# A change to a kernel

A Trainium2 kernel in raw Bass. Each change is traced through the code before it is run; then its result is given, and at the end why.

## The inputs

From the reference program:

~~~python
kernel_name = 'mk_seq_postln_d1_jaxref_r8_635b28'
~~~

The reference program's inputs, by name, type and shape:

~~~text
L0_attn_hidden_states: float32 [4, 256, 512]
L0_attn_in_proj_w: float32 [18560, 512]
L0_attn_conv_w: float32 [10240, 1, 4]
L0_attn_conv_b: float32 [10240]
L0_attn_dt_bias: float32 [128]
L0_attn_A_log: float32 [128]
L0_attn_D: float32 [128]
L0_attn_norm_w: float32 [8192]
L0_attn_out_proj_w: float32 [512, 8192]
L0_ffn_gate_wq: int32 [1376, 512]
L0_ffn_gate_scale: float32 [1376]
L0_ffn_up_wq: int32 [1376, 512]
L0_ffn_up_scale: float32 [1376]
L0_ffn_down_wq: int32 [512, 1376]
L0_ffn_down_scale: float32 [512]
~~~

## The kernel

This version passes the check below. Parts that the changes do not touch are left out, as marked.

~~~python
from contextlib import ExitStack
import numpy as np
import concourse.bass as bass
from concourse import mybir
P = 128
F32, F32R, BF16, I32 = mybir.dt.float32, mybir.dt.float32r, mybir.dt.bfloat16, mybir.dt.int32
ALU = mybir.AluOpType
ACT = mybir.ActivationFunctionType
AX = mybir.AxisListType
BATCH, L, HID = 4, 256, 512
TOK = BATCH * L
NH, HD, NG, NST = 128, 64, 8, 128
DIN = NH * HD
TAPS = 4
EPS = 1e-5
KC = HID // P
TT = TOK // P
NBLK = DIN // P
GB = NBLK // NG
HALF = TOK // 2
SC = L + P
FFN = 1376
FB = -(-FFN // P)
LATE = 8
MASKED = -1.0e30
MG = 4
FIRST = 1
def seq_of(s):
    return 4 * s - 2
def build(nc, hid_t, hid_n, dt_pack, bc_pack, in_pack, out_pack, gu_pack, down_pack, ffn_scale,
          down_scale, s_const, v_const, causal, ident_in, out):
    g_scratch = nc.dram_tensor("g_scratch", [NG, P, BATCH * SC], F32).ap()
    cum_scratch = nc.dram_tensor("cum_scratch", [3, NH, TOK], BF16).ap()
    with ExitStack() as ctx:
        def sb(name, shape, dt=F32):
            return ctx.enter_context(nc.sbuf_tensor(name, shape, dt))
        def sem(name):
            return ctx.enter_context(nc.semaphore(name))
# ... lines 39 to 53 left out
        dt_relu, dt_e, dt_l, dt_t = (work[:, (3 + i) * TOK:(4 + i) * TOK] for i in range(4))
# ... lines 55 to 57 left out
        x_raw = acc[:, :, :].rearrange("p a b -> p (a b)").rearrange("p (k t) -> p k t", k=KC)
        dt_tok = sb("dt_tok", [P, TT, NH])
        g_sb = sb("g_sb", [P, BATCH, SC])
        s_sb = sb("s_sb", [P, 2, 2, 2, L], BF16)
        v_sb = sb("v_sb", [P, 2, 2, 2, L], BF16)
        xc = sb("xc", [P, 2, HALF])
        xs = sb("xs", [P, 2, TT, P])
        m_sb = sb("m_sb", [P, 4, SC])
        cum_parts = m_sb[:, :, :].rearrange("p a b -> p (a b)").bitcast(BF16).rearrange("p (n t) -> p n t", n=3)
        sq = sb("sq", [P, GB, P])
        dsc = sq[:, 0:HID // P, :].rearrange("p a b -> p (a b)")
        scan_ones = sq[:, 0:L // P, :].rearrange("p a b -> p (a b)")
        red = sb("red", [P, P])
        mask = sb("mask", [P, SC])
        ident = sb("ident", [P, P])
        ones = sb("ones", [P, 4])
# ... lines 74 to 76 left out
        ms = sb("ms", [P, TT])
# ... lines 78 to 83 left out
        ip = ctx.enter_context(nc.psum_tensor("ip", [P, 2, 512], F32))
        tr = ctx.enter_context(nc.psum_tensor("tr", [P, 2, 512], F32))
        df = ctx.enter_context(nc.psum_tensor("df", [P, 2, 512], F32))
        yp = ctx.enter_context(nc.psum_tensor("yp", [P, 2, 512], F32))
        SS = 448
        x_in, c_in, acc_in, g_in = [sem(f"x_in{c}") for c in range(KC)], sem("c_in"), sem("acc_in"), sem("g_in")
        raw_in = [sem("raw_in_even"), sem("raw_in_odd")]
        wo_in = [sem("wo_in_even"), sem("wo_in_odd")]
        sv_in = [sem("sv_in0"), sem("sv_in1")]
        g_stored = [sem("g_stored_even"), sem("g_stored_odd")]
        cum_stored, out_stored = sem("cum_stored"), sem("out_stored")
        pool_const, x_hi_done, x_lo_done = sem("pool_const"), sem("x_hi_done"), sem("x_lo_done")
        w_hi_done, w_lo_done, prm_done = sem("w_hi_done"), sem("w_lo_done"), sem("prm_done")
        wo_scaled = sem("wo_scaled")
        wo_hi_done, wo_lo_done = sem("wo_hi_done"), sem("wo_lo_done")
        ip_done, ip_free = sem("ip_done"), sem("ip_free")
        dt_pool = sem("dt_pool")
        dt_act, dt_dve, dt_ready, parts_done = sem("dt_act"), sem("dt_dve"), sem("dt_ready"), sem("parts_done")
        tap0_done, conv_done, tanh_done, silu_done = sem("tap0_done"), sem("conv_done"), sem("tanh_done"), sem("silu_done")
        gtanh_done = sem("gtanh_done")
        g_mm, g_evac, g_masked = sem("g_mm"), sem("g_evac"), sem("g_masked")
        tr_done, tr_free = sem("tr_done"), sem("tr_free")
        diff_done, exp_done, m_done, diag_done = sem("diff_done"), sem("exp_done"), sem("m_done"), sem("diag_done")
        y_free, y_mul = sem("y_free"), sem("y_mul")
        yhi_done, ylo_done, yt_used = sem("yhi_done"), sem("ylo_done"), sem("yt_used")
        sq_done, red_done, ss_done, ms_done, inv_done = (sem(n) for n in ("sq_done", "red_done", "ss_done", "ms_done", "inv_done"))
# ... lines 110 to 118 left out
        def late_down(n):
            return x_hi[:, n - LATE, 0:HID], x_lo[:, n - LATE, 0:HID]
        block = ctx.enter_context(nc.Block())
        def r(ap):
            return ap.bitcast(F32R)
        def bc_bank(j):
            return (ip if j < 2 else yp)[:, j % 2, :]
        def bc_act(par):
            return x_act if par else g_act
        def chunk_tile(c):
            return c // 2, 4 * (c % 2)
        @block.sync
        def _(sp):
# ... lines 132 to 134 left out
            sp.dma_start(w_raw[:, 1, :], bc_pack[0]).then_inc(raw_in[1], 16)
            sp.dma_start(dtp[:, :], dt_pack[:, HID:HID + 2]).then_inc(c_in, 16)
            sp.dma_start(mask[:, :], causal).then_inc(c_in, 16)
            sp.dma_start(ident[:, :], ident_in).then_inc(c_in, 16)
            sp.dma_start(fsc[:, :, :], ffn_scale).then_inc(c_in, 16)
            for q in range(2):
                sp.dma_start(s_sb[:, q, :, :, :], s_const).then_inc(c_in, 16)
                sp.dma_start(v_sb[:, q, :, :, :], v_const).then_inc(c_in, 16)
            def raw_free(s):
                sp.wait_ge(w_lo_done, s - 1)
                sp.wait_ge(prm_done, s - 1)
            def load_bc(s, par):
                raw_free(s)
                sp.dma_start(w_raw[:, par, :], bc_pack[s - 1]).then_inc(raw_in[par], 16)
            def load_in(k, par):
                raw_free(k + 9)
                sp.dma_start(w_raw[:, par, 0:1029], in_pack[k]).then_inc(raw_in[par], 16)
            def store_g(g, par):
                sp.wait_ge(g_masked, g * 4 + 4)
                sp.dma_start(g_scratch[g], g_stage[:, par, :, :]).then_inc(g_stored[par], 16)
# ... lines 155 to 167 left out
            sp.wait_ge(g_stored[0], 16 * 3)
            sp.dma_start(g_sb[:, :, :], g_scratch[0]).then_inc(g_in, 16)
            def load_out(k, par):
                sp.wait_ge(y_free, k * 2)
                sp.wait_ge(wo_lo_done, k * 2)
                sp.dma_start(wo_raw[:, par, :], out_pack[k]).then_inc(wo_in[par], 16)
            def load_sv(k, q):
                rows = cum_scratch[:, :, :].rearrange("n (k h) (q t) -> k q n h t", h=2, q=2)[k, q]
                sp.dma_start(v_sb[0:3, q, :, :, :], rows).then_inc(sv_in[q], 16)
                sp.dma_start(s_sb[3:6, q, :, :, :], rows).then_inc(sv_in[q], 16)
            sp.dma_start(wo_raw[:, 0, :], out_pack[0]).then_inc(wo_in[0], 16)
            sp.wait_ge(parts_done, 3)
            sp.dma_start(cum_scratch.rearrange("n h t -> h n t"), cum_parts[:, :, :]).then_inc(cum_stored, 16)
            sp.wait_ge(cum_stored, 16)
            sp.wait_ge(c_in, 16 * 8)
            load_sv(0, 0)
            load_sv(0, 1)
            store_g(6, 0)
            store_g(7, 1)
            for par in range(2):
                sp.wait_ge(g_stored[par], 16 * NG // 2)
            def one(k, par, ahead=2):
                if ahead >= 2:
                    load_in(k + 2, 1 - par)
                if ahead >= 1:
                    load_out(k + 1, 1 - par)
                    for q in range(2):
                        sp.wait_ge(diff_done, k * 8 + 4 * (q + 1))
                        load_sv(k + 1, q)
            with sp.Fori(0, NG - 1) as g:
                with sp.Fori(0, GB // 2) as pair:
                    for par in range(2):
                        one(g * GB + pair * 2 + par, par)
                sp.wait_ge(m_done, (g + 1) * (8 * GB))
                sp.dma_start(g_sb[:, :, :], g_scratch[g + 1]).then_inc(g_in, 16)
            with sp.Fori(0, GB // 2 - 1) as pair:
                for par in range(2):
# ... lines 205 to 235 left out
            def store_out(t):
                sp.wait_ge(normed, t + (TT + 1))
                sp.dma_start(out[:, t, :], acc[:, t, :]).then_inc(out_stored, 16)
# ... lines 239 to 255 left out
            def inverse_std(n):
                t = n % TT
                pool.wait_ge(ln_var, n + 1)
                pool.tensor_tensor(std_inv[:, t:t + 1], var[:, t:t + 1], neg_half[:, t:t + 1],
                                   ALU.pow).then_inc(ln_inv, 1)
# ... lines 261 to 310 left out
            def one(k, par, kk, g, ahead=True):
                pool.wait_ge(wo_hi_done, k + 1)
                pool.tensor_tensor(r(wo_lo[:, bass.ds(kk, 1), :]), wo_raw[:, par, 0:HID].unsqueeze(1),
                                   wo_hi[:, bass.ds(kk, 1), :], ALU.subtract).then_inc(wo_lo_done, 2)
                if ahead:
                    split_lo(k + 11, 1 - par, 1024, 5)
                gated(k, 0, par, kk, g)
                gated(k, 1, par, kk, g)
# ... lines 319 to 332 left out
                inverse_std(n)
        @block.scalar
        def _(act):
            act.sem_inc(exp_done, 2)
            act.sem_inc(g_evac, 2)
            act.sem_inc(fg_evac, FIRST)
            act.wait_ge(raw_in[0], 16)
# ... lines 340 to 343 left out
            def split_hi(s, par):
                act.wait_ge(raw_in[par], (s - par) * 8 + 16)
                act.wait_ge(ip_done, (s - 2) * 4 + 2)
                act.copy(r(w_hi[:, par, :]), w_raw[:, par, 0:1024]).then_inc(w_hi_done, 1)
            act.wait_ge(raw_in[1], 16)
            act.copy(r(w_hi[:, 1, :]), w_raw[:, 1, 0:1024]).then_inc(w_hi_done, 1)
            act.wait_ge(c_in, 16 * 8)
            act.activation(rate[:, :], dtp[:, 1:2], ACT.Exp).then_inc(dt_act, 1)
            for q in range(2):
                act.wait_ge(ip_done, q + 1)
                act.activation(dt_e[:, q * HALF:(q + 1) * HALF], ip[:, q, :], ACT.Abs,
                               bias=dtp[:, 0:1]).then_inc(dt_act, 1)
            act.wait_ge(dt_act, 3)
            act.activation(dt_e[:, :], dt_e[:, :], ACT.Exp, scale=-1.0).then_inc(dt_act, 1)
            def tap0(seq, c, bank, buf, col, par):
# ... lines 359 to 362 left out
            def tanh(seq, buf, dst):
                act.wait_ge(ip_free, seq + 1)
                act.activation(dst, xc[:, buf, :], ACT.Tanh).then_inc(tanh_done, 1)
# ... lines 366 to 370 left out
            def conv_bc(s, par, stage=0):
                for j in range(1, 5):
                    if stage and 2 <= j < 4:
                        stage_g(s - 2, par, j - 2, first=(stage == 1))
                    if j < 4:
                        tap0(s * 4 + (j - 2), s * 4 + (j - 4), bc_bank(j), j % 2, 5 * (j // 2), par)
                    else:
                        act.wait_ge(prm_done, s + 2)
                        tap0(s * 4 + 2, s * 4, bc_bank(0), 0, 0, 1 - par)
                    i = j - 1
                    tanh(s * 4 + (i - 2), i % 2, bc_act(par)[:, i // 2, (i % 2) * HALF:(i % 2 + 1) * HALF])
                split_hi(s + 2, par)
                if stage:
                    stage_g(s - 2, par, 2)
                    stage_g(s - 2, par, 3)
# ... lines 386 to 397 left out
            def gate_tanh(k, q, par):
                act.wait_ge(ip_done, k * 4 + (37 + q))
                act.activation(g_act[:, par, q * HALF:(q + 1) * HALF], ip[:, q, :], ACT.Tanh,
                               scale=0.5).then_inc(gtanh_done, 1)
            def x_tap0(k, q, par):
                tap0(k * 4 + (34 + q), k * 2 + (32 + q), ip[:, q, :], q, 0, 1 - par)
            def x_tanh(k, q, par):
                tanh(k * 4 + (34 + q), q, x_act[:, par, q * HALF:(q + 1) * HALF])
# ... lines 406 to 412 left out
            gate_tanh(0, 0, 0)
            gate_tanh(0, 1, 0)
            def decay(k, b, heads=(0, 1)):
                act.wait_ge(diag_done, k * 4 + (b + 1))
                for h in heads:
                    u = 2 * b + h
                    act.wait_ge(diff_done, k * 8 + (u + 1))
                    act.activation(m_sb[:, u % 4, :], df[:, u % 2, 0:SC], ACT.Exp).then_inc(exp_done, 1)
            def y_hi(g, c):
                t, b0 = chunk_tile(c)
                act.wait_ge(y_mul, g * (2 * GB) + (2 * GB + (t >= TT // 2)))
                act.wait_ge(yt_used if c % 2 == 0 else out_done, g * TT + (t + 1))
                act.copy(r(yt_hi[:, c % 2, :, :]), y_sb[:, b0:b0 + 4, t * P:(t + 1) * P]).then_inc(yhi_done, 1)
            def one(k, par, kk, g, ahead=2, last=False):
                nxt = 1 - par
                decay(k, 0)
                act.wait_ge(wo_in[par], (k - par) * 8 + 16)
                act.activation(wo_raw[:, par, 0:HID], wo_raw[:, par, 0:HID], ACT.Copy,
                               scale=wo_raw[:, par, HID:HID + 1]).then_inc(wo_scaled, 1)
                if ahead:
                    act.wait_ge(prm_done, k + 11)
                    x_tap0(k + 1, 0, nxt)
                decay(k, 1)
                act.wait_ge(wo_scaled, k + 1)
                act.wait_ge(out_done, g * TT + 1)
                act.copy(r(wo_hi[:, bass.ds(kk, 1), :]), wo_raw[:, par, 0:HID].unsqueeze(1)).then_inc(wo_hi_done, 1)
                if ahead:
                    act.wait_ge(y_mul, k * 2 + 1)
                    x_tap0(k + 1, 1, nxt)
                    x_tanh(k + 1, 0, nxt)
                decay(k, 2)
                if ahead == 2:
                    split_hi(k + 11, nxt)
                if ahead:
                    gate_tanh(k + 1, 0, nxt)
                decay(k, 3, heads=(0,))
                if ahead:
                    x_tanh(k + 1, 1, nxt)
                decay(k, 3, heads=(1,))
                if last:
                    y_hi(g, 0)
                    y_hi(g, 1)
                if ahead:
                    gate_tanh(k + 1, 1, nxt)
            def burst(g, final=False):
                def square(t):
                    act.wait_ge(red_done, g * TT + (t + 1))
                    act.activation(sq[:, :, :], y_sb[:, :, t * P:(t + 1) * P], ACT.Square).then_inc(sq_done, 1)
                square(0)
                if final:
                    gu_hi(0, 0)
                    gu_hi(1, 1)
                for t in range(TT):
                    if t + 1 < TT:
                        y_hi(g, 2 * t + 2)
                        square(t + 1)
                        y_hi(g, 2 * t + 3)
                    if final and t >= 2:
                        turned_hi(t - 2)
            def gu_hi(n, par):
# ... lines 473 to 475 left out
                else:
                    act.wait_ge(fu_done, n * 2 - 2)
                act.copy(r(w_hi[:, par, :]), w_raw[:, par, 0:1024].bitcast(I32)).then_inc(f_hi, 1)
            def turned_hi(t):
                act.wait_ge(xt_done, t + 1)
                act.copy(r(x_hi[:, :, t * P:(t + 1) * P]),
                         tr[:, t % 2, :].rearrange("p (k t) -> p k t", k=KC)).then_inc(xt_hi, 1)
            with act.Fori(0, NG - 1) as g:
                with act.Fori(0, GB // 2 - 1) as pair:
                    for par in range(2):
                        one(g * GB + pair * 2 + par, par, pair * 2 + par, g)
# ... lines 487 to 543 left out
        @block.vector
        def _(dve):
            dve.sem_inc(silu_done, 2)
            dve.sem_inc(y_free, 2)
            dve.sem_inc(out_free, 2)
            dve.sem_inc(ylo_done, FIRST)
            dve.sem_inc(ms_done, FIRST)
            dve.sem_inc(red_done, FIRST)
            dve.sem_inc(fh_done, FIRST)
            for c in range(KC):
                dve.wait_ge(x_hi_done, c + 1)
                dve.tensor_tensor(r(x_lo[:, c, :]), x_raw[:, c, :], x_hi[:, c, :], ALU.subtract).then_inc(x_lo_done, 1)
            dve.wait_ge(c_in, 16 * 8)
            for q in range(2):
                dve.wait_ge(ip_done, q + 1)
                dve.wait_ge(dt_act, q + 2)
                dve.tensor_scalar(dt_relu[:, q * HALF:(q + 1) * HALF], ip[:, q, :], dtp[:, 0:1], 0.0,
                                  ALU.add, ALU.max).then_inc(ip_free, 1)
            def tap(c, s, bank, buf, col, par):
                o = xc[:, buf, :].rearrange("p (b t) -> p b t", b=2)
                i = bank.rearrange("p (b t) -> p b t", b=2)
                if s == 1:
                    dve.wait_ge(tap0_done, c + 1)
                else:
                    dve.wait_ge(conv_done, c * 2 + (s - 1))
                dve.scalar_tensor_tensor(o[:, :, s:], i[:, :, :L - s], prm[:, par, col + 3 - s:col + 4 - s],
                                         o[:, :, s:], ALU.mult,
                                         ALU.add).then_inc(conv_done if s < TAPS - 1 else ip_free, 1)
# ... lines 572 to 574 left out
            def last_silu(s, par):
                silu(s * 4 - 1, 1, bc_act(par)[:, 1, HALF:TOK])
            def conv_bc(s, par, first=False, reciprocals=False):
                for j in range(4):
                    if reciprocals:
                        if j == 0:
                            dve.wait_ge(dt_dve, 3)
                        o = dt_t[:, j * L:(j + 1) * L]
                        dve.reciprocal(o, o).then_inc(dt_dve, 1)
                    tap(s * 4 + (j - 4), 1, bc_bank(j), j % 2, 5 * (j // 2), par)
                    if j >= 1:
                        i = j - 1
                        silu(s * 4 + (i - 4), i % 2, bc_act(par)[:, i // 2, (i % 2) * HALF:(i % 2 + 1) * HALF])
                    elif not first:
                        last_silu(s - 1, 1 - par)
                    for back in (2, 3):
                        tap(s * 4 + (j - 4), back, bc_bank(j), j % 2, 5 * (j // 2), par)
# ... lines 592 to 604 left out
            dve.wait_ge(dt_pool, 3)
            dve.wait_ge(pool_const, 2)
            for b in range(BATCH):
                dve.tensor_tensor_scan(dt_e[:, b * L:(b + 1) * L], scan_ones, dt_t[:, b * L:(b + 1) * L], 0.0,
                                       ALU.mult, ALU.add).then_inc(dt_dve, 1)
            dve.wait_ge(dt_dve, 11)
            dve.tensor_copy(cum_parts[:, 0, :], dt_e[:, :]).then_inc(parts_done, 1)
            dve.wait_ge(parts_done, 1)
            dve.tensor_tensor(dt_e[:, :], dt_e[:, :], cum_parts[:, 0, :], ALU.subtract).then_inc(dt_dve, 1)
            dve.wait_ge(dt_dve, 12)
            dve.tensor_copy(cum_parts[:, 1, :], dt_e[:, :]).then_inc(parts_done, 1)
            dve.wait_ge(parts_done, 2)
            dve.tensor_tensor(cum_parts[:, 2, :], dt_e[:, :], cum_parts[:, 1, :], ALU.subtract).then_inc(parts_done, 1)
            conv_bc(8, 0)
            def x_tap(k, q, s, par):
                tap(k * 2 + (32 + q), s, ip[:, q, :], q, 0, 1 - par)
            def x_silu(k, q, par):
                silu(k * 2 + (32 + q), q, x_act[:, par, q * HALF:(q + 1) * HALF])
            def gate(k, q, par):
                dve.wait_ge(gtanh_done, k * 2 + (q + 1))
                o = g_act[:, par, q * HALF:(q + 1) * HALF]
                dve.scalar_tensor_tensor(o, o, 1.0, ip[:, q, :], ALU.add, ALU.mult).then_inc(ip_free, 1)
            def x_times_dt(k, q, par):
                dve.wait_ge(tr_done, k * 2 + (3 + q))
                o = xs[:, par, 4 * q:4 * q + 4, :].rearrange("p t (h d) -> p t h d", h=2)
                i = tr[:, q, :].rearrange("p (t h d) -> p t h d", t=4, h=2)
                d = dt_tok[:, 4 * q:4 * q + 4, bass.ds(k * 2, 2)].unsqueeze(3).broadcast_to([P, 4, 2, HD])
                dve.tensor_tensor(o, i, d, ALU.mult).then_inc(tr_free, 1)
            for q in range(2):
                dve.wait_ge(tr_done, q + 1)
                dve.tensor_copy(dt_tok[:, 4 * q:4 * q + 4, :],
                                tr[:, q, :].rearrange("p (t h) -> p t h", t=4)).then_inc(tr_free, 1)
# ... lines 637 to 644 left out
            x_silu(0, 1, 0)
            gate(0, 0, 0)
            gate(0, 1, 0)
            dve.wait_ge(tr_free, 2)
            x_times_dt(0, 0, 0)
            x_times_dt(0, 1, 0)
            def score(k, b, h):
                u = 2 * b + h
                dve.wait_ge(exp_done, k * 8 + (u + 3))
                dve.scalar_tensor_tensor(m_sb[:, u % 4, :], m_sb[:, u % 4, :], 1.0, g_sb[:, b, :],
                                         ALU.min, ALU.mult).then_inc(m_done, 1)
            def y_skip(k, q, par):
                x = x_act[:, par, q * HALF:(q + 1) * HALF]
                dve.wait_ge(diag_done, k * 4 + (2 * q + 4))
                dve.scalar_tensor_tensor(x, x, wo_raw[:, par, HID + 1:HID + 2], yp[:, q, :],
                                         ALU.mult, ALU.add).then_inc(y_free, 1)
            def one(k, par, g, ahead=True, last=False):
                nxt = 1 - par
                dve.wait_ge(g_in, g * 16 + 16)
                score(k, 0, 0)
                score(k, 0, 1)
                for b in (1, 2):
                    if ahead:
                        x_tap(k + 1, b - 1, 1, nxt)
                        if b == 2:
                            x_silu(k + 1, 0, nxt)
                    score(k, b, 0)
                    if ahead:
                        x_tap(k + 1, b - 1, 2, nxt)
                    score(k, b, 1)
                    if ahead:
                        x_tap(k + 1, b - 1, 3, nxt)
                if ahead:
                    x_times_dt(k + 1, 0, nxt)
                score(k, 3, 0)
                dve.wait_ge(wo_in[par], (k - par) * 8 + 16)
                if last:
                    y_skip(k, 0, par)
                if ahead:
                    x_silu(k + 1, 1, nxt)
                score(k, 3, 1)
                if ahead:
                    gate(k + 1, 0, nxt)
                if not last:
                    y_skip(k, 0, par)
                    gate(k + 1, 1, nxt)
                    x_times_dt(k + 1, 1, nxt)
                    y_skip(k, 1, par)
            def burst(g, final=False):
                def rest(c):
                    t, b0 = chunk_tile(c)
                    dve.wait_ge(yhi_done, g * (2 * TT) + (c + 1))
                    dve.tensor_tensor(r(yt_lo[:, c % 2, :, :]), y_sb[:, b0:b0 + 4, t * P:(t + 1) * P],
                                      yt_hi[:, c % 2, :, :], ALU.subtract).then_inc(ylo_done, 1)
                def sum_squares(t):
                    dve.wait_ge(sq_done, g * TT + (t + 1))
                    dve.wait_ge(ss_done, g * TT + (t + 1))
                    dve.tensor_reduce(red[:, :], sq[:, :, :].rearrange("p k t -> p t k"), AX.X,
                                      ALU.add).then_inc(red_done, 1)
                rest(0)
                rest(1)
                if not final:
                    gate(g * GB + GB, 1, 0)
                sum_squares(0)
                if not final:
                    x_times_dt(g * GB + GB, 1, 0)
                y_skip(g * GB + (GB - 1), 1, 1)
                if final:
                    gu_lo(0, 0)
                    gu_lo(1, 1)
                for t in range(TT):
                    dve.wait_ge(ss_done, g * TT + (t + 2))
                    dve.tensor_scalar(ms[:, t:t + 1], df[:, 0, SS + t:SS + t + 1], 1.0 / (GB * P), 4 * EPS,
                                      ALU.mult, ALU.add).then_inc(ms_done, 1)
                    if t + 1 < TT:
                        rest(2 * t + 2)
                        sum_squares(t + 1)
                    dve.wait_ge(out_done, g * TT + (t + 2))
                    dve.wait_ge(inv_done, g * TT + (t + 1))
                    dve.scalar_tensor_tensor(acc[:, t, :], ip[:, t % 2, :], inv[:, t:t + 1], acc[:, t, :],
                                             ALU.mult, ALU.add).then_inc(out_free, 1)
                    if t + 1 < TT:
                        rest(2 * t + 3)
                    if final:
                        dve.wait_ge(out_free, (NG - 1) * TT + (t + 3))
                        moments(t)
                        if t >= 2:
                            turned_lo(t - 2)
                        normalize(t)
# ... lines 734 to 750 left out
            def gu_lo(n, par):
                dve.wait_ge(f_hi, n + 1)
                dve.tensor_tensor(r(w_lo[:, par, :]), w_raw[:, par, 0:1024].bitcast(I32), w_hi[:, par, :],
                                  ALU.subtract).then_inc(f_lo, 1)
# ... lines 755 to 831 left out
        def _(pe):
# ... lines 833 to 881 left out
            def step(g, par, of):
                of(g + 2, par, 0)
                of(g + 2, par, 1)
                group_scores(g, par, 0)
                of(g + 2, par, 2)
                group_scores(g, par, 1)
                of(g + 2, par, 3)
                group_scores(g, par, 2)
                group_scores(g, par, 3)
            with pe.Fori(0, NG // 2 - 1) as pair:
                for par in range(2):
                    step(pair * 2 + par, par, bc_unit)
            step(NG - 2, 0, bc_unit)
            pe.wait_ge(c_in, 16 * 8)
            pe.wait_ge(dt_ready, 1)
            for q in range(2):
                for t in range(4):
                    last = pe.transpose(tr[:, q, t * P:(t + 1) * P], dt_l[:, (4 * q + t) * P:(4 * q + t + 1) * P], ident[:, :])
                last.then_inc(tr_done, 1)
            step(NG - 1, 1, unit)
            def turn(k, q, par):
                pe.wait_ge(silu_done, k * 2 + (35 + q))
                pe.wait_ge(tr_free, k * 2 + (1 + q))
                for t in range(4):
                    last = pe.transpose(tr[:, q, t * P:(t + 1) * P], x_act[:, par, (4 * q + t) * P:(4 * q + t + 1) * P],
                                        ident[:, :])
                last.then_inc(tr_done, 1)
            turn(0, 0, 0)
            turn(0, 1, 0)
            pe.wait_ge(g_evac, 2 + NG * BATCH)
            def differences(k, b):
                if b % 2 == 0:
                    pe.wait_ge(sv_in[b // 2], k * 32 + 32)
                for h in range(2):
                    u = 2 * b + h
                    pe.wait_ge(exp_done, k * 8 + (u + 1))
                    s, v = s_sb[:, b // 2, h, b % 2, :], v_sb[:, b // 2, h, b % 2, :]
                    pe.matmul(df[:, u % 2, 0:L], s[:, 0:P], v, start=True, stop=True)
                    pe.matmul(df[:, u % 2, L:SC], s[:, P:L], v[:, P:L], start=True, stop=True).then_inc(diff_done, 1)
            def scan(k, b, par):
                q, o = b // 2, (b % 2) * L
                if b % 2 == 0:
                    pe.wait_ge(tr_free, k * 2 + (3 + q))
                    pe.wait_ge(y_free, k * 2 + (q + 1))
                pe.wait_ge(m_done, k * 8 + (2 * b + 2))
                for j in range(2):
                    for h in range(2):
                        cols = slice(0, L) if j == 0 else slice(L, SC)
                        last = pe.matmul(yp[h * HD:(h + 1) * HD, q, o + j * P:o + L],
                                         xs[:, par, 2 * b + j, h * HD:(h + 1) * HD],
                                         m_sb[:, (2 * b + h) % 4, cols], start=(j == 0), stop=(j == 1),
                                         skip_group_check=True)
                last.then_inc(diag_done, 1)
            def one(k, par, g, ahead=True):
                pe.wait_ge(ms_done, g * TT + 1)
                for b in range(BATCH):
                    differences(k, b)
                    if b < 2:
                        pe.wait_ge(out_free, g * TT + (b + 1))
                    if b > 0:
                        scan(k, b - 1, par)
                    if ahead:
                        unit(k + 10, par, b)
                        if b >= 2:
                            turn(k + 1, b - 2, 1 - par)
                scan(k, BATCH - 1, par)
# ... lines 948 to 954 left out
            def burst(g, read, final=False):
                pe.wait_ge(wo_lo_done, g * (2 * GB) + (2 * GB + 2))
                for c in range(2 * TT):
                    t, b0 = chunk_tile(c)
                    if c == 0:
                        pe.wait_ge(ip_free, read if final else read - 1)
                        pe.wait_ge(yhi_done, g * (2 * TT) + 1)
                    elif c == 2 and not final:
                        pe.wait_ge(ip_free, read)
                    if c > 0:
                        pe.wait_ge(ylo_done, g * (2 * TT) + (c + 2))
                    if c % 2 == 0 and t >= 2:
                        pe.wait_ge(out_free, g * TT + (t + 1))
                    if c % 2 == 1:
                        pe.wait_ge(red_done, g * TT + (t + 2))
                        pe.wait_ge(ms_done, g * TT + (t + 1))
                        pe.matmul(df[:, 0, SS + t:SS + t + 1], red[:, :], ones[:, 0:1], start=True,
                                  stop=True).then_inc(ss_done, 1)
                    parts = [(i, n) for n in range(3) for i in range(4)] if c == 0 else [(i, n) for i in range(4) for n in range(3)]
                    for i, n in parts:
                        if c == 0 and (i, n) == (0, 2):
                            pe.wait_ge(ylo_done, g * (2 * TT) + 2)
                        y, w = ((yt_hi, wo_hi), (yt_hi, wo_lo), (yt_lo, wo_hi))[n]
                        last = pe.matmul(ip[:, t % 2, :], r(y[:, c % 2, i, :]), r(w[:, b0 + i, :]),
                                         start=(c % 2 == 0 and (i, n) == (0, 0)), stop=(c % 2 == 1 and (i, n) == (3, 2)))
                    last.then_inc(yt_used if c % 2 == 0 else out_done, 1)
                    if final and c % 2 == 1 and t >= 1:
                        turn_normed(t - 1)
# ... lines 983 to 1018 left out
            def down(t, half):
                pe.wait_ge(fo_free, t + 1)
                for c in range(3):
                    nb = min(4, FB - 4 * c)
                    par = (3 * half + c) % 2
                    pe.wait_ge(h_lo, t * 3 + (c + 1))
                    pe.wait_ge(fd_lo, LATE if c < 2 else FB)
                    for i in range(nb):
                        blk = 4 * c + i
                        for n in range(3):
                            y = yt_hi if n < 2 else yt_lo
                            w = (wo_lo if n == 1 else wo_hi)[:, blk, :] if blk < LATE else late_down(blk)[n % 2]
                            last = pe.matmul(ip[:, half, :], r(y[:, par, i, :]), r(w), start=(blk == 0 and n == 0),
                                             stop=(blk == FB - 1 and n == 2))
                    if c < 2:
                        last.then_inc(h_used, 1)
                last.then_inc(fo_done, 1)
            with pe.Fori(0, TT // 2) as pair:
                for half in range(2):
                    down(pair * 2 + half, half)
def _difference_rows():
    s = np.zeros((P, L), np.float32)
    v = np.zeros((P, L), np.float32)
    s[0:3] = 1.0
    v[3:6] = -1.0
    for half in range(2):
        for n in range(P // MG):
            row = 32 * (1 + half) + n
            s[row, half * P + n * MG:half * P + (n + 1) * MG] = 1.0
            v[row, half * P:half * P + n * MG] = MASKED
    return s, v
def kernel(**inputs):
    import numpy as _np
    import concourse.bacc as _bacc
# ... lines 1053 to 1067 left out
    def padded(x):
        return _np.concatenate([x, _np.zeros((FB * P - FFN,) + x.shape[1:], x.dtype)], 0)
    def turned(x):
        return padded(x).reshape(FB, P, KC, P).transpose(0, 3, 2, 1).reshape(FB, P, HID)
    gu_pack = _np.concatenate([turned(a["L0_ffn_gate_wq"]), turned(a["L0_ffn_up_wq"])], 2)
    down_pack = padded(a["L0_ffn_down_wq"].T).reshape(FB, P, HID)
    scales = _np.stack([padded(a["L0_ffn_gate_scale"]).reshape(FB, P), padded(a["L0_ffn_up_scale"]).reshape(FB, P)])
    s_rows, v_rows = _difference_rows()
    bf16 = _np.dtype("bfloat16")
    tri = _np.triu(_np.ones((P, P), _np.float32))
    arrays = {
        "hid_t": hid.T.reshape(KC, P, TOK).transpose(1, 0, 2),
        "hid_n": hid.reshape(TT, P, HID).transpose(1, 0, 2),
        "dt_pack": dt_pack, "bc_pack": bc_pack, "in_pack": in_pack, "out_pack": out_pack,
        "gu_pack": gu_pack, "down_pack": down_pack,
        "ffn_scale": scales.transpose(2, 0, 1),
        "down_scale": a["L0_ffn_down_scale"][None, :],
        "s_const": _np.tile(s_rows, (1, 4)).astype(bf16).reshape(P, 2, 2, L),
        "v_const": _np.tile(v_rows, (1, 4)).astype(bf16).reshape(P, 2, 2, L),
        "causal": _np.concatenate([tri, _np.ones((P, P), _np.float32), tri], 1),
        "ident_in": _np.eye(P, dtype=_np.float32),
    }
    nc = _bacc.Bacc("TRN2", target_bir_lowering=False, num_devices=1)
    args = []
    for name in arrays:
        arrays[name] = _np.ascontiguousarray(arrays[name])
        args.append(nc.dram_tensor(name, arrays[name].shape, _mybir.dt.from_np(arrays[name].dtype),
                                   kind="ExternalInput").ap())
    args.append(nc.dram_tensor("out", (P, TT, HID), _mybir.dt.float32, kind="ExternalOutput").ap())
# ... lines 1097 to 1101 left out
~~~

## The check

Each version is built for the chip and then run in the instruction-level simulator with its race detector on. The run must end, and the outputs must be finite and agree with the reference within bounds. A version can fail by a data race, a semaphore race, a deadlock, NaN or inf, wrong values, a read of memory that it has not written, or a refusal by the build. The simulator fills memory that was never written with NaN and refuses most reads of bytes that still belong to an earlier tile. The race detector takes semaphore waits and drains, with what follows from them, as order. Queue order serves between TensorE's matmuls and transposes, except in the row-tile case below; on another engine it does not order a compute instruction's write after an earlier compute instruction's read, whatever the distance. It also counts as data races, when nothing orders them, two engines on one PSUM bank and 32-partition quadrant, reads included; two matmuls from different row tiles of one tiling mode into one bank and quadrant; and two Pool instructions in which different Q7 cores both read or both write the same 16 partitions, the cores being counted from each operand's start partition. A wait on an engine's compute instruction covers its earlier compute instructions. Most reads of SBUF or PSUM bytes last written under another tensor's name are refused, padding included.

## Change 1, to the kernel above

~~~diff
--- before.py
+++ after.py
@@ -22,15 +22,13 @@
 FFN = 1376
 FB = -(-FFN // P)
 LATE = 8
-MASKED = -1.0e30
-MG = 4
 FIRST = 1
 def seq_of(s):
     return 4 * s - 2
 def build(nc, hid_t, hid_n, dt_pack, bc_pack, in_pack, out_pack, gu_pack, down_pack, ffn_scale,
-          down_scale, s_const, v_const, causal, ident_in, out):
+          down_scale, causal, ident_in, out):
     g_scratch = nc.dram_tensor("g_scratch", [NG, P, BATCH * SC], F32).ap()
-    cum_scratch = nc.dram_tensor("cum_scratch", [3, NH, TOK], BF16).ap()
+    cum_scratch = nc.dram_tensor("cum_scratch", [NH, TOK], F32).ap()
     with ExitStack() as ctx:
         def sb(name, shape, dt=F32):
             return ctx.enter_context(nc.sbuf_tensor(name, shape, dt))
@@ -58,13 +56,12 @@
         x_raw = acc[:, :, :].rearrange("p a b -> p (a b)").rearrange("p (k t) -> p k t", k=KC)
         dt_tok = sb("dt_tok", [P, TT, NH])
         g_sb = sb("g_sb", [P, BATCH, SC])
-        s_sb = sb("s_sb", [P, 2, 2, 2, L], BF16)
-        v_sb = sb("v_sb", [P, 2, 2, 2, L], BF16)
+        cum_i = sb("cum_i", [P, 2, 2, HALF])
+        neg_cum_j = sb("neg_cum_j", [P, TT, NH])
         xc = sb("xc", [P, 2, HALF])
         xs = sb("xs", [P, 2, TT, P])
         m_sb = sb("m_sb", [P, 4, SC])
-        cum_parts = m_sb[:, :, :].rearrange("p a b -> p (a b)").bitcast(BF16).rearrange("p (n t) -> p n t", n=3)
-        sq = sb("sq", [P, GB, P])
+        sq = xs[:, 1, :, :]
         dsc = sq[:, 0:HID // P, :].rearrange("p a b -> p (a b)")
         scan_ones = sq[:, 0:L // P, :].rearrange("p a b -> p (a b)")
         red = sb("red", [P, P])
@@ -89,7 +86,7 @@
         x_in, c_in, acc_in, g_in = [sem(f"x_in{c}") for c in range(KC)], sem("c_in"), sem("acc_in"), sem("g_in")
         raw_in = [sem("raw_in_even"), sem("raw_in_odd")]
         wo_in = [sem("wo_in_even"), sem("wo_in_odd")]
-        sv_in = [sem("sv_in0"), sem("sv_in1")]
+        cum_in = [sem("cum_in0"), sem("cum_in1")]
         g_stored = [sem("g_stored_even"), sem("g_stored_odd")]
         cum_stored, out_stored = sem("cum_stored"), sem("out_stored")
         pool_const, x_hi_done, x_lo_done = sem("pool_const"), sem("x_hi_done"), sem("x_lo_done")
@@ -98,12 +95,12 @@
         wo_hi_done, wo_lo_done = sem("wo_hi_done"), sem("wo_lo_done")
         ip_done, ip_free = sem("ip_done"), sem("ip_free")
         dt_pool = sem("dt_pool")
-        dt_act, dt_dve, dt_ready, parts_done = sem("dt_act"), sem("dt_dve"), sem("dt_ready"), sem("parts_done")
+        dt_act, dt_dve, dt_ready = sem("dt_act"), sem("dt_dve"), sem("dt_ready")
         tap0_done, conv_done, tanh_done, silu_done = sem("tap0_done"), sem("conv_done"), sem("tanh_done"), sem("silu_done")
         gtanh_done = sem("gtanh_done")
         g_mm, g_evac, g_masked = sem("g_mm"), sem("g_evac"), sem("g_masked")
         tr_done, tr_free = sem("tr_done"), sem("tr_free")
-        diff_done, exp_done, m_done, diag_done = sem("diff_done"), sem("exp_done"), sem("m_done"), sem("diag_done")
+        exp_done, m_done, diag_done = sem("exp_done"), sem("m_done"), sem("diag_done")
         y_free, y_mul = sem("y_free"), sem("y_mul")
         yhi_done, ylo_done, yt_used = sem("yhi_done"), sem("ylo_done"), sem("yt_used")
         sq_done, red_done, ss_done, ms_done, inv_done = (sem(n) for n in ("sq_done", "red_done", "ss_done", "ms_done", "inv_done"))
@@ -137,9 +134,6 @@
             sp.dma_start(mask[:, :], causal).then_inc(c_in, 16)
             sp.dma_start(ident[:, :], ident_in).then_inc(c_in, 16)
             sp.dma_start(fsc[:, :, :], ffn_scale).then_inc(c_in, 16)
-            for q in range(2):
-                sp.dma_start(s_sb[:, q, :, :, :], s_const).then_inc(c_in, 16)
-                sp.dma_start(v_sb[:, q, :, :, :], v_const).then_inc(c_in, 16)
             def raw_free(s):
                 sp.wait_ge(w_lo_done, s - 1)
                 sp.wait_ge(prm_done, s - 1)
@@ -171,17 +165,15 @@
                 sp.wait_ge(y_free, k * 2)
                 sp.wait_ge(wo_lo_done, k * 2)
                 sp.dma_start(wo_raw[:, par, :], out_pack[k]).then_inc(wo_in[par], 16)
-            def load_sv(k, q):
-                rows = cum_scratch[:, :, :].rearrange("n (k h) (q t) -> k q n h t", h=2, q=2)[k, q]
-                sp.dma_start(v_sb[0:3, q, :, :, :], rows).then_inc(sv_in[q], 16)
-                sp.dma_start(s_sb[3:6, q, :, :, :], rows).then_inc(sv_in[q], 16)
+            def load_cum(k, q):
+                rows = cum_scratch.rearrange("(k h) (q t) -> k q h t", h=2, q=2)[k, q]
+                sp.dma_start(cum_i[:, q, :, :], rows.unsqueeze(0).broadcast_to([P, 2, HALF])).then_inc(cum_in[q], 16)
             sp.dma_start(wo_raw[:, 0, :], out_pack[0]).then_inc(wo_in[0], 16)
-            sp.wait_ge(parts_done, 3)
-            sp.dma_start(cum_scratch.rearrange("n h t -> h n t"), cum_parts[:, :, :]).then_inc(cum_stored, 16)
+            sp.wait_ge(dt_dve, 11)
+            sp.dma_start(cum_scratch, dt_e[:, :]).then_inc(cum_stored, 16)
             sp.wait_ge(cum_stored, 16)
-            sp.wait_ge(c_in, 16 * 8)
-            load_sv(0, 0)
-            load_sv(0, 1)
+            load_cum(0, 0)
+            load_cum(0, 1)
             store_g(6, 0)
             store_g(7, 1)
             for par in range(2):
@@ -192,13 +184,13 @@
                 if ahead >= 1:
                     load_out(k + 1, 1 - par)
                     for q in range(2):
-                        sp.wait_ge(diff_done, k * 8 + 4 * (q + 1))
-                        load_sv(k + 1, q)
+                        sp.wait_ge(exp_done, k * 8 + 4 * (q + 1))
+                        load_cum(k + 1, q)
             with sp.Fori(0, NG - 1) as g:
                 with sp.Fori(0, GB // 2) as pair:
                     for par in range(2):
                         one(g * GB + pair * 2 + par, par)
-                sp.wait_ge(m_done, (g + 1) * (8 * GB))
+                sp.wait_ge(m_done, (g + 1) * (8 * GB) + 2)
                 sp.dma_start(g_sb[:, :, :], g_scratch[g + 1]).then_inc(g_in, 16)
             with sp.Fori(0, GB // 2 - 1) as pair:
                 for par in range(2):
@@ -333,7 +325,6 @@
                 inverse_std(n)
         @block.scalar
         def _(act):
-            act.sem_inc(exp_done, 2)
             act.sem_inc(g_evac, 2)
             act.sem_inc(fg_evac, FIRST)
             act.wait_ge(raw_in[0], 16)
@@ -347,7 +338,7 @@
                 act.copy(r(w_hi[:, par, :]), w_raw[:, par, 0:1024]).then_inc(w_hi_done, 1)
             act.wait_ge(raw_in[1], 16)
             act.copy(r(w_hi[:, 1, :]), w_raw[:, 1, 0:1024]).then_inc(w_hi_done, 1)
-            act.wait_ge(c_in, 16 * 8)
+            act.wait_ge(c_in, 16 * 4)
             act.activation(rate[:, :], dtp[:, 1:2], ACT.Exp).then_inc(dt_act, 1)
             for q in range(2):
                 act.wait_ge(ip_done, q + 1)
@@ -413,11 +404,14 @@
             gate_tanh(0, 0, 0)
             gate_tanh(0, 1, 0)
             def decay(k, b, heads=(0, 1)):
-                act.wait_ge(diag_done, k * 4 + (b + 1))
+                act.wait_ge(cum_in[b // 2], k * 16 + 16)
                 for h in heads:
-                    u = 2 * b + h
-                    act.wait_ge(diff_done, k * 8 + (u + 1))
-                    act.activation(m_sb[:, u % 4, :], df[:, u % 2, 0:SC], ACT.Exp).then_inc(exp_done, 1)
+                    u, o, head = 2 * b + h, (b % 2) * L, bass.ds(k * 2 + h, 1)
+                    act.wait_ge(m_done, k * 8 + (u + 1))
+                    act.activation(df[:, u % 2, 0:L], cum_i[:, b // 2, h, o:o + L], ACT.Exp,
+                                   bias=neg_cum_j[:, 2 * b, head])
+                    act.activation(df[:, u % 2, L:SC], cum_i[:, b // 2, h, o + P:o + L], ACT.Exp,
+                                   bias=neg_cum_j[:, 2 * b + 1, head]).then_inc(exp_done, 1)
             def y_hi(g, c):
                 t, b0 = chunk_tile(c)
                 act.wait_ge(y_mul, g * (2 * GB) + (2 * GB + (t >= TT // 2)))
@@ -457,6 +451,8 @@
             def burst(g, final=False):
                 def square(t):
                     act.wait_ge(red_done, g * TT + (t + 1))
+                    if t == 0:
+                        act.wait_ge(diag_done, g * (4 * GB) + (4 * GB + 2))
                     act.activation(sq[:, :, :], y_sb[:, :, t * P:(t + 1) * P], ACT.Square).then_inc(sq_done, 1)
                 square(0)
                 if final:
@@ -480,6 +476,7 @@
                 act.wait_ge(xt_done, t + 1)
                 act.copy(r(x_hi[:, :, t * P:(t + 1) * P]),
                          tr[:, t % 2, :].rearrange("p (k t) -> p k t", k=KC)).then_inc(xt_hi, 1)
+            act.wait_ge(g_evac, 2 + NG * BATCH)
             with act.Fori(0, NG - 1) as g:
                 with act.Fori(0, GB // 2 - 1) as pair:
                     for par in range(2):
@@ -544,6 +541,7 @@
         @block.vector
         def _(dve):
             dve.sem_inc(silu_done, 2)
+            dve.sem_inc(m_done, 2)
             dve.sem_inc(y_free, 2)
             dve.sem_inc(out_free, 2)
             dve.sem_inc(ylo_done, FIRST)
@@ -553,7 +551,7 @@
             for c in range(KC):
                 dve.wait_ge(x_hi_done, c + 1)
                 dve.tensor_tensor(r(x_lo[:, c, :]), x_raw[:, c, :], x_hi[:, c, :], ALU.subtract).then_inc(x_lo_done, 1)
-            dve.wait_ge(c_in, 16 * 8)
+            dve.wait_ge(c_in, 16 * 4)
             for q in range(2):
                 dve.wait_ge(ip_done, q + 1)
                 dve.wait_ge(dt_act, q + 2)
@@ -607,14 +605,6 @@
             for b in range(BATCH):
                 dve.tensor_tensor_scan(dt_e[:, b * L:(b + 1) * L], scan_ones, dt_t[:, b * L:(b + 1) * L], 0.0,
                                        ALU.mult, ALU.add).then_inc(dt_dve, 1)
-            dve.wait_ge(dt_dve, 11)
-            dve.tensor_copy(cum_parts[:, 0, :], dt_e[:, :]).then_inc(parts_done, 1)
-            dve.wait_ge(parts_done, 1)
-            dve.tensor_tensor(dt_e[:, :], dt_e[:, :], cum_parts[:, 0, :], ALU.subtract).then_inc(dt_dve, 1)
-            dve.wait_ge(dt_dve, 12)
-            dve.tensor_copy(cum_parts[:, 1, :], dt_e[:, :]).then_inc(parts_done, 1)
-            dve.wait_ge(parts_done, 2)
-            dve.tensor_tensor(cum_parts[:, 2, :], dt_e[:, :], cum_parts[:, 1, :], ALU.subtract).then_inc(parts_done, 1)
             conv_bc(8, 0)
             def x_tap(k, q, s, par):
                 tap(k * 2 + (32 + q), s, ip[:, q, :], q, 0, 1 - par)
@@ -625,7 +615,7 @@
                 o = g_act[:, par, q * HALF:(q + 1) * HALF]
                 dve.scalar_tensor_tensor(o, o, 1.0, ip[:, q, :], ALU.add, ALU.mult).then_inc(ip_free, 1)
             def x_times_dt(k, q, par):
-                dve.wait_ge(tr_done, k * 2 + (3 + q))
+                dve.wait_ge(tr_done, k * 2 + (5 + q))
                 o = xs[:, par, 4 * q:4 * q + 4, :].rearrange("p t (h d) -> p t h d", h=2)
                 i = tr[:, q, :].rearrange("p (t h d) -> p t h d", t=4, h=2)
                 d = dt_tok[:, 4 * q:4 * q + 4, bass.ds(k * 2, 2)].unsqueeze(3).broadcast_to([P, 4, 2, HD])
@@ -645,13 +635,19 @@
             x_silu(0, 1, 0)
             gate(0, 0, 0)
             gate(0, 1, 0)
-            dve.wait_ge(tr_free, 2)
+            for q in range(2):
+                dve.wait_ge(tr_done, q + 3)
+                dve.tensor_scalar(neg_cum_j[:, 4 * q:4 * q + 4, :], tr[:, q, :].rearrange("p (t h) -> p t h", t=4),
+                                  -1.0, None, ALU.mult).then_inc(tr_free, 1)
+            dve.wait_ge(tr_free, 4)
             x_times_dt(0, 0, 0)
             x_times_dt(0, 1, 0)
             def score(k, b, h):
                 u = 2 * b + h
-                dve.wait_ge(exp_done, k * 8 + (u + 3))
-                dve.scalar_tensor_tensor(m_sb[:, u % 4, :], m_sb[:, u % 4, :], 1.0, g_sb[:, b, :],
+                if h == 0:
+                    dve.wait_ge(diag_done, k * 4 + (b + 1))
+                dve.wait_ge(exp_done, k * 8 + (u + 1))
+                dve.scalar_tensor_tensor(m_sb[:, u % 4, :], df[:, u % 2, 0:SC], 1.0, g_sb[:, b, :],
                                          ALU.min, ALU.mult).then_inc(m_done, 1)
             def y_skip(k, q, par):
                 x = x_act[:, par, q * HALF:(q + 1) * HALF]
@@ -714,7 +710,7 @@
                     gu_lo(1, 1)
                 for t in range(TT):
                     dve.wait_ge(ss_done, g * TT + (t + 2))
-                    dve.tensor_scalar(ms[:, t:t + 1], df[:, 0, SS + t:SS + t + 1], 1.0 / (GB * P), 4 * EPS,
+                    dve.tensor_scalar(ms[:, t:t + 1], yp[:, 0, SS + t:SS + t + 1], 1.0 / (GB * P), 4 * EPS,
                                       ALU.mult, ALU.add).then_inc(ms_done, 1)
                     if t + 1 < TT:
                         rest(2 * t + 2)
@@ -892,7 +888,7 @@
                 for par in range(2):
                     step(pair * 2 + par, par, bc_unit)
             step(NG - 2, 0, bc_unit)
-            pe.wait_ge(c_in, 16 * 8)
+            pe.wait_ge(c_in, 16 * 4)
             pe.wait_ge(dt_ready, 1)
             for q in range(2):
                 for t in range(4):
@@ -901,29 +897,25 @@
             step(NG - 1, 1, unit)
             def turn(k, q, par):
                 pe.wait_ge(silu_done, k * 2 + (35 + q))
-                pe.wait_ge(tr_free, k * 2 + (1 + q))
+                pe.wait_ge(tr_free, k * 2 + (3 + q))
                 for t in range(4):
                     last = pe.transpose(tr[:, q, t * P:(t + 1) * P], x_act[:, par, (4 * q + t) * P:(4 * q + t + 1) * P],
                                         ident[:, :])
                 last.then_inc(tr_done, 1)
+            pe.wait_ge(dt_dve, 11)
+            for q in range(2):
+                pe.wait_ge(tr_free, q + 1)
+                for t in range(4):
+                    last = pe.transpose(tr[:, q, t * P:(t + 1) * P], dt_e[:, (4 * q + t) * P:(4 * q + t + 1) * P], ident[:, :])
+                last.then_inc(tr_done, 1)
             turn(0, 0, 0)
             turn(0, 1, 0)
-            pe.wait_ge(g_evac, 2 + NG * BATCH)
-            def differences(k, b):
-                if b % 2 == 0:
-                    pe.wait_ge(sv_in[b // 2], k * 32 + 32)
-                for h in range(2):
-                    u = 2 * b + h
-                    pe.wait_ge(exp_done, k * 8 + (u + 1))
-                    s, v = s_sb[:, b // 2, h, b % 2, :], v_sb[:, b // 2, h, b % 2, :]
-                    pe.matmul(df[:, u % 2, 0:L], s[:, 0:P], v, start=True, stop=True)
-                    pe.matmul(df[:, u % 2, L:SC], s[:, P:L], v[:, P:L], start=True, stop=True).then_inc(diff_done, 1)
             def scan(k, b, par):
                 q, o = b // 2, (b % 2) * L
                 if b % 2 == 0:
-                    pe.wait_ge(tr_free, k * 2 + (3 + q))
+                    pe.wait_ge(tr_free, k * 2 + (5 + q))
                     pe.wait_ge(y_free, k * 2 + (q + 1))
-                pe.wait_ge(m_done, k * 8 + (2 * b + 2))
+                pe.wait_ge(m_done, k * 8 + (2 * b + 4))
                 for j in range(2):
                     for h in range(2):
                         cols = slice(0, L) if j == 0 else slice(L, SC)
@@ -935,7 +927,6 @@
             def one(k, par, g, ahead=True):
                 pe.wait_ge(ms_done, g * TT + 1)
                 for b in range(BATCH):
-                    differences(k, b)
                     if b < 2:
                         pe.wait_ge(out_free, g * TT + (b + 1))
                     if b > 0:
@@ -968,7 +959,7 @@
                     if c % 2 == 1:
                         pe.wait_ge(red_done, g * TT + (t + 2))
                         pe.wait_ge(ms_done, g * TT + (t + 1))
-                        pe.matmul(df[:, 0, SS + t:SS + t + 1], red[:, :], ones[:, 0:1], start=True,
+                        pe.matmul(yp[:, 0, SS + t:SS + t + 1], red[:, :], ones[:, 0:1], start=True,
                                   stop=True).then_inc(ss_done, 1)
                     parts = [(i, n) for n in range(3) for i in range(4)] if c == 0 else [(i, n) for i in range(4) for n in range(3)]
                     for i, n in parts:
@@ -1036,17 +1027,6 @@
             with pe.Fori(0, TT // 2) as pair:
                 for half in range(2):
                     down(pair * 2 + half, half)
-def _difference_rows():
-    s = np.zeros((P, L), np.float32)
-    v = np.zeros((P, L), np.float32)
-    s[0:3] = 1.0
-    v[3:6] = -1.0
-    for half in range(2):
-        for n in range(P // MG):
-            row = 32 * (1 + half) + n
-            s[row, half * P + n * MG:half * P + (n + 1) * MG] = 1.0
-            v[row, half * P:half * P + n * MG] = MASKED
-    return s, v
 def kernel(**inputs):
     import numpy as _np
     import concourse.bacc as _bacc
@@ -1072,8 +1052,6 @@
     gu_pack = _np.concatenate([turned(a["L0_ffn_gate_wq"]), turned(a["L0_ffn_up_wq"])], 2)
     down_pack = padded(a["L0_ffn_down_wq"].T).reshape(FB, P, HID)
     scales = _np.stack([padded(a["L0_ffn_gate_scale"]).reshape(FB, P), padded(a["L0_ffn_up_scale"]).reshape(FB, P)])
-    s_rows, v_rows = _difference_rows()
-    bf16 = _np.dtype("bfloat16")
     tri = _np.triu(_np.ones((P, P), _np.float32))
     arrays = {
         "hid_t": hid.T.reshape(KC, P, TOK).transpose(1, 0, 2),
@@ -1082,8 +1060,6 @@
         "gu_pack": gu_pack, "down_pack": down_pack,
         "ffn_scale": scales.transpose(2, 0, 1),
         "down_scale": a["L0_ffn_down_scale"][None, :],
-        "s_const": _np.tile(s_rows, (1, 4)).astype(bf16).reshape(P, 2, 2, L),
-        "v_const": _np.tile(v_rows, (1, 4)).astype(bf16).reshape(P, 2, 2, L),
         "causal": _np.concatenate([tri, _np.ones((P, P), _np.float32), tri], 1),
         "ident_in": _np.eye(P, dtype=_np.float32),
     }
~~~

### Trace

**Step 1. Inventory, in diff order.**
- Constants: `MASKED`, `MG`, `s_const`, `v_const` go. `cum_scratch` becomes fp32 `[NH, TOK]`.
- Buffers: `s_sb`, `v_sb`, `cum_parts` go. `cum_i` [P,2,2,512] and `neg_cum_j` [P,8,128] come. `sq` becomes `xs[:, 1, :, :]`, and so do `dsc` and `scan_ones`.
- Semaphores: `sv_in` becomes `cum_in`; `parts_done` and `diff_done` go.
- SP: four constant loads go. `load_cum` broadcasts rows. Waits move to `dt_dve`, `exp_done` and `m_done ... + 2`.
- ACT: the `exp_done` credit goes, and `c_in` waits fall to 64. `decay` writes `df` from `cum_i` with bias `neg_cum_j`. `square(0)` waits on `diag_done`. A `g_evac` wait is added.
- DVE: `m_done` credit of 2. The parts code goes. `tr_done` shifts by 2. `neg_cum_j` is written from `tr`. `score` reads `df` and writes `m_sb`. `ms` reads `yp`.
- PE: new transposes of `dt_e`. `tr_free` shifts by 2, `differences` goes, `m_done` shifts by 2, and the sum of squares goes to `yp[:, 0, 448+t]`.
- Host: the two constant arrays go.

**Step 2. `c_in` count.** The printed increments left are dtp, mask, ident and fsc: 4 × 16 = 64. The printed waits are `16 * 4`. Pool's waits are left out, and nothing is concluded about them.

**Step 3. Is the sum of squares safe in `yp` bank 0?** PE waits `red_done >= g*TT + 2` before the t = 0 matmul. That increment comes from `sum_squares(0)`, which DVE issues after `y_skip(k, 0, par)`, the last reader of bank 0. The late `y_skip(..., 1, 1)` reads bank 1. Later writes wait on `ms_done` t + 1, and the next group's `scan` follows `pe.wait_ge(ms_done, g * TT + 1)`. The start flag clears bits in bank 0 only, and no sum is open there. Closed.

**Step 4. `sq` on `xs[:, 1]`.** Shapes agree: GB = 64/8 = 8 and TT = 8. The last block of a group has par 1, so `scan` reads these bytes. `diag_done` seems to carry a hidden credit of 2: the printed `y_skip` waits for 4 at k = 0, q = 0, where two scans are needed. For g = 0, `square(0)` waits for 34 = 32 scans + 2, which is all of them. The reverse direction is `x_times_dt` for the next odd block after the `tensor_reduce` of t = 7. PE waits `red_done >= g*8 + 9`, then increments `ss_done`, and DVE waits on that, so the chain holds. For `scan_ones`, PE waits `dt_dve` 11 before the `dt_e` transposes, and DVE waits on their `tr_done`; the scans' reads come before any write of `xs[:, 1]`.

**Step 5. `df` and `m_sb` rotation.** `decay` waits `m_done >= k*8+u+1`. With the credit of 2 that is score u−2, the last reader of bank u%2. `score` waits `exp_done >= k*8+u+1`, which is exp u itself; the first ACT write of the pair is covered by the second's increment. For k = 3, u = 5 these are 30 and 30. `m_sb[u%4]`: the wait `diag_done >= k*4+b+1`, less 2, leaves scan b−2 complete. PE `scan` waits `k*8+2b+4`: two credits plus both heads. SP's group wait is 64(g+1)+2, all scores. The counts agree.

**Step 6. Can the loop deadlock?** Exp u needs score u−2. Score (k,2,0) needs scan(k,0), which PE issues at b = 1 after the scores of b = 0. `x_tap(k+1, 1, 1)` needs ACT's `x_tap0`, which stands after `decay(k, 1)`; that needs only scores 0 and 1. `x_silu(k+1, 1)` needs a tanh after exp 6, which needs score 4. No cycle shows in the printed lines.

**Step 7. `cum_i`.** The row store waits `dt_dve` 11 (4 reciprocals and 4 scans above 3). The loads follow `cum_stored` 16. ACT waits `cum_in[q] >= k*16+16`, and the next load waits `exp_done >= k*8+4(q+1)`, after the last reader of half q. Ordered.

**Step 8. `neg_cum_j`: who orders its write before ACT's first read?** The writer is DVE:
`dve.tensor_scalar(neg_cum_j[:, 4 * q:4 * q + 4, :], ..., -1.0, None, ALU.mult).then_inc(tr_free, 1)`
It stands after `gate(0, 0, 0)` and `gate(0, 1, 0)`. The gates wait `gtanh_done` 1 and 2, which ACT raises in `gate_tanh(0, 0, 0)` and `gate_tanh(0, 1, 0)`.

The reader is ACT in `one(0, ...)`, `decay(0, 0)`, with `bias=neg_cum_j[:, 2 * b, head]`. The waits printed between `gate_tanh(0, 1, 0)` and that read are these:
- `act.wait_ge(g_evac, 34)`: the evacuations of the group scores. PE issues those scores before the `dt_e` transposes. `stage_g` is left out, but the printed DVE lines from the gates to the write raise no `g_evac`.
- `cum_in[0] >= 16`: SP gets there through `dt_dve` 11 and `cum_stored`; neither depends on the write.
- `m_done >= 1` for u = 0 and `>= 2` for u = 1: both met at once by `dve.sem_inc(m_done, 2)` at the top of the DVE stream.

The write raises only `tr_free`. Its printed waiters are on DVE itself and on PE, and ACT waits on nothing that follows from them before u = 0. From u = 2 on, `m_done >= 3` needs score 0, which comes after the write. The first two heads' exps have no such cover.

**Step 9. Could an earlier ACT wait cover it?** No. DVE's write needs `gtanh_done` 2, raised by ACT's last instruction before the loop, so no earlier ACT wait can follow from the write. Engines run independently and synchronise only through semaphores, as the Trainium skill's architecture overview says. After that tanh, DVE still has two gates to run, so ACT may well read bytes never written.

**Step 10. Remaining places.** Exp without the mask rows can overflow for i < j. `ALU.min` with 1.0 and a zero in `g_sb` would cancel an inf, though an inf in `df` is possible; the decay magnitudes are not printed. The DVE operands in `score` are one PSUM and one SBUF tensor, which is legal. `df` writes are fp32 from ACT, also legal.

**Step 11. Weighing.** The missing edge from `neg_cum_j`'s write to `decay(0, 0)` exists on every schedule. It is an unordered write and read of the same SBUF bytes. The same fault may show as a read of unwritten memory, depending on which check speaks first. Overflow is only possible. The forecast is a data race on `neg_cum_j` between Vector and Scalar.

Verdict before the run: it fails with a data race (chance of passing: 10 in 100).

### Result

The version read memory that it had not written, or went out of bounds.

~~~text
RuntimeError: Attempt to read data for sbuf tensor neg_cum_j (id: 22) accessed memory that's uninitialized
~~~

## Why change 1 failed

Another version passed the same check. Against the failing version (the hunks that bear on the fault; 9 others are left out):

~~~diff
--- before.py
+++ after.py
@@ -477,6 +484,8 @@
                 act.copy(r(x_hi[:, :, t * P:(t + 1) * P]),
                          tr[:, t % 2, :].rearrange("p (k t) -> p k t", k=KC)).then_inc(xt_hi, 1)
             act.wait_ge(g_evac, 2 + NG * BATCH)
+            act.wait_ge(tr_free, 4)
+            act.wait_ge(stair_done, 6)
             with act.Fori(0, NG - 1) as g:
                 with act.Fori(0, GB // 2 - 1) as pair:
                     for par in range(2):
~~~

The error names `neg_cum_j`, which has one writer and one printed reader. DVE writes it after `gate(0, 1, 0)`, in the `tensor_scalar(neg_cum_j[:, 4 * q:4 * q + 4, :], ...)` pair that takes `tr_free` to 3 and 4. ACT reads it in `decay(0, 0)` as `bias=neg_cum_j[:, 2 * b, head]`.

The waits in front of that read are `g_evac` 34, `cum_in[0] >= 16` and `m_done >= 1`. The `sem_inc(m_done, 2)` meets the last, for u = 1 as well. None follows from the write.

ACT's preceding instruction, `gate_tanh(0, 1, 0)`, releases DVE's second gate, and only after that gate does DVE write. ACT can therefore reach the exp first, and the message shows that in this run it found bytes nobody had written.

The repair adds `act.wait_ge(tr_free, 4)` before the loop. The wait on `stair_done` beside it belongs to hunks that are left out, and the count on `tr_free` alone already orders this write before the read. The count is exact: two `dt_tok` copies plus two `neg_cum_j` writes. This is a cure, since every later reader is behind it.

The deciding rule is the Trainium skill's architecture overview: engines run in parallel and are ordered only by semaphores. The unwritten read comes from the message. A chip would be harmed too: it could use leftover SBUF bytes as the bias of the first decays, with wrong numbers and probably no error (not run).

The trace in hindsight. Steps 8 and 9 reached the real cause; step 11 chose the wrong outcome. It said the missing edge "may show as a read of unwritten memory, depending on which check speaks first", then forecast a race without weighing the order of events.

The printed code favoured the other outcome. This is the first write of `neg_cum_j`. `gate_tanh(0, 1, 0)` is the last ACT work before the read, while DVE still owes `gate(0, 1, 0)`, the `tr_done` wait and the write. Step 9 overstates this a little with "two gates": `gate(0, 0, 0)` waits only for `gtanh_done` 1 and may be finished by then, so only the second gate is sure to remain. Nothing guarantees that order, since `cum_in` might hold ACT longer, but the reader is the likely first arrival. The simulator then stops at the read itself.

Step 10's overflow doubt was not settled by this run. The passing version also waits on `stair_done`, but the hunks behind that semaphore are left out, so they settle nothing here. Whether the failing version would overflow is not run.

To carry over. When a change adds a buffer written once before a loop and read by another engine inside it, check that some wait before the first read follows from that write, and discount waits met by a starting credit. If the edge is missing and the reader's path is the shorter, expect an unwritten read before a race report.
